# A change to a kernel

A Trainium2 kernel in raw Bass. Each change is traced through the code before it is run; then its result is given, and at the end why.

## The inputs

From the reference program:

~~~python
kernel_name = 'mk_audio_tower_d1_tok_audfeat512_r4_81dd2d'
~~~

The reference program's inputs, by name, type and shape:

~~~text
x: float32 [32, 125, 24]
L0_tok_W: float32 [128, 120]
L0_tok_b: float32 [128]
L0_tok_gamma: float32 [128]
L0_tok_beta: float32 [128]
L0_attn_Wq: float32 [128, 128]
L0_attn_bq: float32 [128]
L0_attn_Wk: float32 [128, 128]
L0_attn_bk: float32 [128]
L0_attn_Wv: float32 [128, 128]
L0_attn_bv: float32 [128]
L0_attn_Wo: float32 [128, 128]
L0_attn_bo: float32 [128]
L0_ffn_gate_w: float32 [16, 128]
L0_ffn_re_w1: float32 [16, 128, 512]
L0_ffn_re_b1: float32 [16, 512]
L0_ffn_re_w2: float32 [16, 512, 128]
L0_ffn_re_b2: float32 [16, 128]
L0_ffn_se_w1: float32 [2, 128, 512]
L0_ffn_se_b1: float32 [2, 512]
L0_ffn_se_w2: float32 [2, 512, 128]
L0_ffn_se_b2: float32 [2, 128]
~~~

## The kernel

This version passes the check below. Parts that the changes do not touch are left out, as marked.

~~~python
from contextlib import ExitStack
import concourse.bass as bass
from concourse import mybir
P = 128
F32 = mybir.dt.float32
ALU = mybir.AluOpType
ACT = mybir.ActivationFunctionType
AX = mybir.AxisListType
COLUMNS = [("tok_b", 1), ("tok_gamma", 1), ("tok_beta", 1), ("bk", 1), ("bq", 2),
           ("parity", 2), ("b1", 8), ("bv", 1)]
WIDE = [("wk", 128), ("wq", 128), ("wv", 128), ("wo", 128), ("gate", 16), ("ident", 128), ("head_of", 8),
        ("before", 128), ("every", 128), ("before_e", 256), ("numbers", 136), ("item_no", 128),
        ("region_at", 16), ("region_0", 16)]
ROWS = [("bo", 128), ("ones", 128)]
def spans(groups):
    at, out = 0, {}
    for name, width in groups:
        out[name] = (at, at + width)
        at += width
    return out, at
def count(n, most):
    if isinstance(n, int):
        return None if n <= 0 else min(n, most)
    return n
def build(nc, xT, tok_w, columns, wide, rows, re_w1, re_w2, se_w1, se_w2, re_b2, se_b2, re_b1, spare, out):
    D, B, T = xT.shape
    CTX = tok_w.shape[0] // D
    S = T - CTX + 1
    C = tok_w.shape[1]
    H, DH = 8, 16
    HP = 2 * DH
    G = H * HP // P
    E, _, F = re_w1.shape
    SH = se_w1.shape[0]
    EX = E + SH
    FB = F // P
    K = 4
    CB = 4
    NCH = B // CB
    QR = P // CB
    CW = CB * S
    N = B * S
    TS = P
    NT = (K * N + E * (TS - 1)) // TS
    WE = F + FB + FB * C
    U = 16
    R = 8
    PRE = 8
    GS = 4
    CAP = N + TS
    NULL_AT = E * CAP
    SPARE = 16
    WU = F + FB
    GATE_AT = 14
    NG = B // GS
    RANK_B = GATE_AT + GS - 6
    IN_LOOP = (B - 1 - RANK_B) // GS + 1
    LOW = S // 16 * 16
    MAGIC = 12582912.0
    BN_EPS = LN_EPS = 1e-5
    ATT_EPS = 1e-6
# ... lines 62 to 64 left out
    with ExitStack() as ctx:
        def sb(name, shape):
            return ctx.enter_context(nc.sbuf_tensor(name, shape, F32))
        def sem(name):
            return ctx.enter_context(nc.semaphore(name))
# ... lines 70 to 93 left out
        eps_col = sb("eps_col", [S, 1])
        xlnt = sb("xlnt", [P, 2, S])
        w_flat = sb("w_flat", [P, 34 * S])
        w_t = w_flat[:, 0:4 * WU].rearrange("p (n w) -> p n w", n=4)
# ... lines 98 to 101 left out
        hg_t = sb("hg_t", [P, 4, FB, TS])
        k_t = hg_t[:, :, :, :].rearrange("p n f t -> p (n f t)")[:, 0:4 * S].rearrange("p (n s) -> p n s", n=4)
        kden = sb("kden", [S, 2, H])
        krec = sb("krec", [S, 4, H])
        top_s = sb("top_s", [S, 4, H])
        q_t = sb("q_t", [P, 4, G, S])
        pad_v = sb("pad_v", [P, 4 * H * HP])
        v_pad = pad_v[0:S, :].rearrange("s (n h d) -> s n h d", n=4, h=H)
# ... lines 110 to 115 left out
        BE = B * E
# ... lines 117 to 132 left out
        place = ctx.enter_context(nc.sbuf_tensor("place", [S, B, 8], mybir.dt.uint32))
# ... lines 134 to 147 left out
        tile_step = sb("tile_step", [S, E])
        tail_at = sb("tail_at", [S, E])
        slot_f = sb("slot_f", [S, K, GS])
        slot_u = ctx.enter_context(nc.sbuf_tensor("slot_u", [S, K, B], mybir.dt.uint32))
        ids_u = ctx.enter_context(nc.sbuf_tensor("ids_u", [S, K, B], mybir.dt.uint32))
        tail_u = ctx.enter_context(nc.sbuf_tensor("tail_u", [1, E], mybir.dt.int32))
        tile_e = sb("tile_e", [1, NT])
        tile_row = sb("tile_row", [1, NT])
        tile_u = ctx.enter_context(nc.sbuf_tensor("tile_u", [1, NT], mybir.dt.int32))
        row_u = ctx.enter_context(nc.sbuf_tensor("row_u", [1, NT], mybir.dt.int32))
        b2_sb = store[:, 0:CB * C].rearrange("p (n c) -> p n c", n=CB)
        xg_ids = xg[:, :, :].bitcast(mybir.dt.uint32)
        yg = pad_v[:, 0:R * C].rearrange("p (n c) -> p n c", n=R)
        back = w_all[:, :, :].rearrange("p e w -> p (e w)")[0:S, 0:B * K * C].rearrange("s (b k c) -> s b k c", b=B, k=K)
        ordered = nc.dram_tensor("ordered", [NULL_AT + SPARE * TS, C + 1], F32, kind="Internal").ap()
        results = nc.dram_tensor("results", [K * N + 2 * SPARE * TS, C], F32, kind="Internal").ap()
        ident = wide_sb[:, wide_at["ident"][0]:wide_at["ident"][1]]
        ident_s = ident[0:S, 0:S]
        wk = wide_sb[:, wide_at["wk"][0]:wide_at["wk"][1]]
        wq = wide_sb[:, wide_at["wq"][0]:wide_at["wq"][1]]
        wv = wide_sb[:, wide_at["wv"][0]:wide_at["wv"][1]]
        wo = wide_sb[:, wide_at["wo"][0]:wide_at["wo"][1]]
        gate_w = wide_sb[:, wide_at["gate"][0]:wide_at["gate"][1]]
        head_of = wide_sb[:, wide_at["head_of"][0]:wide_at["head_of"][1]]
        before = wide_sb[0:S, wide_at["before"][0]:wide_at["before"][0] + S]
        every = wide_sb[0:S, wide_at["every"][0]:wide_at["every"][0] + S]
        before_e = wide_sb[0:S, wide_at["before_e"][0]:wide_at["before_e"][1]].rearrange("p (e f) -> p e f", e=E)
        numbers = wide_sb[:, wide_at["numbers"][0]:wide_at["numbers"][1]]
        item_no = wide_sb[0:S, wide_at["item_no"][0]:wide_at["item_no"][1]].rearrange("s (k b) -> s k b", k=K)
        region_at = wide_sb[0:S, wide_at["region_at"][0]:wide_at["region_at"][1]]
        region_0 = wide_sb[0:S, wide_at["region_0"][0]:wide_at["region_0"][1]]
        bo = rows_sb[0:1, row_at["bo"][0]:row_at["bo"][1]]
        ones = rows_sb[0:1, row_at["ones"][0]:row_at["ones"][0] + S]
        def column(name, n=0):
            at = col_at[name][0] + n
            return cols_sb[:, at:at + 1]
        ps = ctx.enter_context(nc.psum_tensor("ps", [P, 8, 512], F32))
        PT0, PT1, MA, MD = 4, 5, 6, 7
        V_AT, KS_AT, PR_AT, LG_AT = 0, C, 2 * C, 3 * C
        X_AT = 2 * S
        RK_AT = LG_AT + CB * E
        frames_in = [sem("frames_in0"), sem("frames_in1")]
        tokw_in = sem("tokw_in")
        params_in = sem("params_in")
        w_in = sem("w_in")
        stored = sem("stored")
        pads_zero = sem("pads_zero")
        tok_psum = sem("tok_psum")
        tok_sb = sem("tok_sb")
        tok_stats = sem("tok_stats")
        bn_step = sem("bn_step")
        bn_var = sem("bn_var")
        bn_log = sem("bn_log")
        bn_std = sem("bn_std")
        yt_sb = sem("yt_sb")
        y_psum = sem("y_psum")
        y_sb = sem("y_sb")
        y_stats = sem("y_stats")
        var1 = sem("var1")
        exp_table = sem("exp_table")
        rstd1_ok = sem("rstd1_ok")
        ln1_log = sem("ln1_log")
        null_in = sem("null_in")
        ln_step = sem("ln_step")
        ln_sum = sem("ln_sum")
        x_ln = sem("x_ln")
        x_t_psum = sem("x_t_psum")
        x_t_sb = sem("x_t_sb")
        bias_added = sem("bias_added")
        k_psum = sem("k_psum")
        k_sb = sem("k_sb")
        v_psum = sem("v_psum")
        ks_psum = sem("ks_psum")
        ks_read = sem("ks_read")
        ks_rec = sem("ks_rec")
        v_sb = sem("v_sb")
        s_psum = sem("s_psum")
        s_max = [sem("s_max0"), sem("s_max1")]
        s_top = [sem("s_top0"), sem("s_top1")]
        s_exp = [sem("s_exp0"), sem("s_exp1")]
        p_t_psum = [sem("p_t_psum0"), sem("p_t_psum1")]
        p_t_sb = [sem("p_t_sb0"), sem("p_t_sb1")]
        bo_psum = sem("bo_psum")
        bo_sb = sem("bo_sb")
        pv_psum = sem("pv_psum")
        o_kept = sem("o_kept")
        o_psum = sem("o_psum")
        o_rec = sem("o_rec")
        o_sb = sem("o_sb")
        o_t_psum = sem("o_t_psum")
        o_t_sb = sem("o_t_sb")
        pr_psum = sem("pr_psum")
        h2_sb = sem("h2_sb")
        h2_st = sem("h2_st")
        ln2_step = sem("ln2_step")
        var2 = sem("var2")
        ln2_log = sem("ln2_log")
        rstd2_ok = sem("rstd2_ok")
        x2_sb = sem("x2_sb")
        x2t_psum = sem("x2t_psum")
        x2t_sb = sem("x2t_sb")
        lg_psum = sem("lg_psum")
        lg_sb = sem("lg_sb")
        top_sb = sem("top_sb")
        place_sb = sem("place_sb")
        expert_sb = sem("expert_sb")
        pick_sb = sem("pick_sb")
        chosen_ok = sem("chosen_ok")
        rank_in = sem("rank_in")
        before_ok = sem("before_ok")
        ranks_psum = sem("ranks_psum")
        ranked = sem("ranked")
        hits_ok = sem("hits_ok")
        slot_sb = sem("slot_sb")
# ... lines 262 to 299 left out
        def after(eng, s, n, most=B, per=1):
            n = count(n, most)
            if n is not None:
                eng.wait_ge(s, n * per if per != 1 else n)
        def slots(slot, most, least):
            for i in range(-most, B - least):
                slot(i)
        def up_bank(c, n):
            return (6, 0, 1, 2, 3, 6, 0, 1)[n] if c == 0 else (n + 2) % 4
        def lives(b):
            return not isinstance(b, int) or 0 <= b < B
        def slots_of_tiles(eng, slot):
            cuts = [U, 3 * U, 6 * U, U + (NT - 2 - U) // U * U]
            for i in range(-2, U):
                slot(i, i % U)
            for n in range(len(cuts) - 1):
                with eng.Fori(cuts[n], cuts[n + 1] - (U - 1), U) as i:
                    for u in range(U):
                        slot(i + u, u)
            for i in range(cuts[-1], NT):
                slot(i, i % U)
        def rounds(t, r, of, first):
            return 16 * (t // of + first) if isinstance(t, int) else t * (16 // of) + (16 * first - 16 // of * r)
        def has(t):
            return not isinstance(t, int) or 0 <= t < NT
        PADS = 7
# ... lines 326 to 380 left out
        W_ALL = 16 * (E // 4 * (1 + FB) + 3)
# ... lines 382 to 393 left out
            def normalise(b):
                nc.gpsimd.tensor_scalar(x2_rows[:, b, 0:C], y_all[:, b, :], mean1[:, b:b + 1], rstd1[:, b:b + 1],
                                        ALU.subtract, ALU.mult).then_inc(x_ln, 1)
            def add_bias(b):
                pool.wait_ge(x_ln, b + 1)
                nc.gpsimd.tensor_tensor(y_all[:, b, :], y_all[:, b, :], bo_all[:, :], ALU.add).then_inc(bias_added, 1)
            def write_ids(q, k):
                if k == 0:
                    pool.wait_ge(slots_ok, q + 1)
                else:
                    pool.wait_ge(sorted_in[q % 2], 16 * GS * (q // 2 * K + k))
                seqs = slice(GS * q, GS * q + GS)
                nc.gpsimd.tensor_copy(row_ids[:, seqs, C], ids_u[:, k, seqs]).then_inc(ids_set, 1)
            def scatter(q, k, u):
                b = GS * q + u
                pool.indirect_dma_start(ordered, bass.IndirectOffsetOnAxis(ap=slot_u[:, k, b:b + 1], axis=0),
                                        x2_rows[:, b, :], None).then_inc(sorted_in[q % 2], 16)
# ... lines 411 to 427 left out
            def save(t):
                pool.wait_ge(yg_sb, t + 1)
                pool.indirect_dma_start(results, bass.IndirectOffsetOnAxis(ap=xg_ids[:, t % U, C:C + 1], axis=0),
                                        yg[:, t % R, :], None).then_inc(yg_out[t % R], 16)
            for t in range(NT):
                save(t)
            for c in range(NCH):
                pool.wait_ge(back_in[c], 32)
                for b in range(c * CB, (c + 1) * CB):
                    sc = nc.gpsimd.tensor_scalar(back[:, b, 1, :], back[:, b, 1, :], gate_v[:, 1, b:b + 1], None, ALU.mult)
                sc.then_inc(scaled_pool, 1)
        @block.tensor
        def _(pe):
            pe.wait_ge(tokw_in, 32)
            windows = frames.rearrange("p (b t) -> p b t", b=B)
            def tok_chunk(c, p):
                after(pe, tok_sb, c - 1, NCH)
                nc.tensor.matmul(ps[:, p, 0:CW], tokw_sb[:, :], windows[:, c * CB:(c + 1) * CB, 0:S],
                                 start=True, stop=True).then_inc(tok_psum, 1)
            for c in range(NCH):
                if c % (NCH // 2) == 0:
                    pe.wait_ge(frames_in[c // (NCH // 2)], 16 * CTX)
                tok_chunk(c, c % 2)
            pe.wait_ge(params_in, 32)
            for c in range(NCH):
                pe.wait_ge(yt_sb, c + 1)
                after(pe, y_sb, c - 1)
                for s in range(CB):
                    mm = nc.tensor.transpose(ps[0:S, 2 + c % 2, s * C:(s + 1) * C],
                                             yt[:, c % 2, s * S:(s + 1) * S], ident)
                mm.then_inc(y_psum, 1)
            nc.tensor.matmul(ps[0:1, MD, 0:C], column("bv"), wo, start=True, stop=False)
            nc.tensor.matmul(ps[0:1, MD, 0:C], ones[0:1, 0:1], bo, start=False, stop=True).then_inc(bo_psum, 1)
            pe.wait_ge(bo_sb, 1)
            nc.tensor.matmul(ps[0:S, MD, 0:C], ones, bo_v[:, :], start=True, stop=True).then_inc(bo_psum, 1)
            pe.wait_ge(bo_sb, 2)
            def ranks(g):
                pe.wait_ge(chosen_ok, g + 1)
                pe.wait_ge(before_ok, g + 1)
                nc.tensor.matmul(ps[0:S, MD, RK_AT:RK_AT + E], before, rank[:, :, GS - 1], start=True, stop=False)
                nc.tensor.matmul(ps[0:S, MD, RK_AT:RK_AT + E], every, before_now[:, g, :], start=False,
                                 stop=True).then_inc(ranks_psum, 1)
            def ma_free(i, last, x, k):
                for s, name, n in ((x_t_sb, "x", x), (k_sb, "k", k)):
                    if name in last or not 5 <= i < B+3:
                        after(pe, s, n)
            def md_free(i, last, p, r, s, v, l):
                for s, name, n in ((h2_sb, "p", p), (ranked, "r", r), (ks_read, "s", s), (v_sb, "v", v), (lg_sb, "l", l)):
                    if name in last or not 13 <= i < B+3:
                        if name == "l":
                            after(pe, s, n // CB, NCH)
                        elif name == "r":
                            after(pe, s, (n - RANK_B + GS - 1) // GS, IN_LOOP)
                        else:
                            after(pe, s, n)
            def pt0_free(i, last, w, a, o):
                for s, name, n in ((o_kept, "w", w), (p_t_sb[0], "a", a), (o_t_sb, "o", o)):
                    if name in last or not 8 <= i < B+5:
                        after(pe, s, n)
            def pt1_free(i, last, y, n, b):
                for s, name, n in ((x2t_sb, "y", y), (o_sb, "n", n), (p_t_sb[1], "b", b)):
                    if name in last or not 13 <= i < B+5:
                        after(pe, s, n)
            def up(c, n):
                e, fb = n // FB, n % FB
                if c > 0:
                    pe.wait_ge(f1_sb, c * SH * FB + n - 3)
                elif n == 0:
                    pe.wait_ge(w_in, W_ALL)
                    pe.wait_ge(x_t_sb, B)
                    pe.wait_ge(k_sb, B)
                elif n < 5:
                    pe.wait_ge(s_exp[(n - 1) // 2], B)
                else:
                    pe.wait_ge(f1_sb, n - 4)
                nc.tensor.matmul(ps[:, up_bank(c, n), 0:CW], w1_sb[:, e, fb * P:(fb + 1) * P],
                                 xt_all[:, bass.ts(c, CB), :], start=True, stop=True).then_inc(f1_psum, 1)
            def down(c, s):
                bank = 4 + c % 2 if c else 6
                if s == 0 and c == 0:
                    pe.wait_ge(f1_sb, 6)
                if s == 0 and c > 2:
                    pe.wait_ge(shared_sb, c - 1)
                for e in range(SH):
                    if s == 0:
                        pe.wait_ge(f1_sb, c * (SH * FB) + (e + 1) * FB)
                    for fb in range(FB):
                        mm = nc.tensor.matmul(ps[0:S, bank, s * C:(s + 1) * C], act_t[:, e, fb, s * S:(s + 1) * S],
                                              w2_sb[:, e, fb, :], start=(e == 0 and fb == 0),
                                              stop=(e == SH - 1 and fb == FB - 1))
                if s == CB - 1:
                    mm.then_inc(f2_psum, 1)
            def slot(i):
                if lives(i - 4):
                    b = i - 4
                    pe.wait_ge(x_ln, b + 1)
                    ma_free(i, "k", k=i - 4, x=i - 4)
                    nc.tensor.transpose(ps[:, MA, X_AT:X_AT + S], x2_rows[:, b, 0:C], ident_s).then_inc(x_t_psum, 1)
                if lives(i - 7):
                    b = i - 7
                    pe.wait_ge(p_t_sb[0], b + 1)
                    pe.wait_ge(v_sb, b + 1)
                    pt0_free(i, "o", o=i - 7, a=i - 6, w=i - 7)
                    for n in range(4):
                        mm = nc.tensor.matmul(ps[HP * n:HP * n + HP, PT0, 0 * S:1 * S],
                                              v_pad[:, b % 4, 0 + n, :], prob_t[:, b % 2, 0, n, :],
                                              start=True, stop=True)
                if lives(i - 8):
                    b = i - 8
                    pe.wait_ge(o_t_sb, b + 1)
                    md_free(i, "l", l=i - 12, v=i - 4, s=i - 5, p=i - 8, r=i - 8)
                    if b >= RANK_B and (b - RANK_B) % GS == 0:
                        ranks((b - RANK_B) // GS)
                    nc.tensor.matmul(ps[0:S, MD, PR_AT:PR_AT + C], o_t[:, b % 2, :], wo, start=True, stop=True).then_inc(pr_psum, 1)
                if lives(i - 7):
                    b = i - 7
                    pe.wait_ge(p_t_sb[1], b + 1)
                    pt0_free(i, "o", o=i - 7, a=i - 6, w=i - 7)
                    for n in range(4):
                        mm = nc.tensor.matmul(ps[HP * n:HP * n + HP, PT0, 1 * S:2 * S],
                                              v_pad[:, b % 4, 4 + n, :], prob_t[:, b % 2, 1, n, :],
                                              start=True, stop=True)
                    mm.then_inc(pv_psum, 1)
                if i == B + 8:
                    down(0, 1)
                if i == B + 9:
                    down(0, 2)
                    pe.wait_ge(ranked, IN_LOOP + 1)
                if i == B + 10:
                    down(0, 3)
                if i == B + 11:
                    up(1, 0)
                    up(1, 1)
                if lives(i - 12):
                    b = i - 12
                    pe.wait_ge(x2_sb, b + 1)
                    pt1_free(i, "b", b=i - 6, n=i - 7, y=i - 12)
                    nc.tensor.transpose(ps[:, PT1, 0:S], x2_rows[:, b, 0:C], ident_s).then_inc(x2t_psum, 1)
                if lives(i - 5):
                    b = i - 5
                    pe.wait_ge(k_sb, b + 1)
                    md_free(i, "pr", p=i - 7, r=i - 7, l=i - 12, v=i - 4, s=i - 5)
                    nc.tensor.matmul(ps[0:S, MD, KS_AT:KS_AT + H], k_t[:, b % 4, :], head_of, start=True, stop=True).then_inc(ks_psum, 1)
                if lives(i - 4):
                    b = i - 4
                    pe.wait_ge(x_t_sb, b + 1)
                    ma_free(i, "x", x=i - 3, k=i - 4)
                    nc.tensor.matmul(ps[:, MA, 0:S], wk, xlnt[:, b % 2, :], start=True, stop=True)
                    nc.tensor.matmul(ps[:, MA, S:2 * S], wq, xlnt[:, b % 2, :], start=True, stop=True).then_inc(k_psum, 1)
                if lives(i - 6):
                    b = i - 6
                    pe.wait_ge(s_exp[0], b + 1)
                    pt0_free(i, "w", w=i - 6, o=i - 7, a=i - 6)
                    for n in range(4):
                        mm = nc.tensor.transpose(ps[0:S, PT0, n * S:(n + 1) * S], prob[:, b % 2, 0, n, :], ident_s)
                    mm.then_inc(p_t_psum[0], 1)
                if i == B + 5:
                    up(0, 1)
                    up(0, 2)
                if lives(i - 4):
                    b = i - 4
                    pe.wait_ge(x_t_sb, b + 1)
                    md_free(i, "s", s=i - 4, p=i - 7, r=i - 7, l=i - 12, v=i - 4)
                    nc.tensor.matmul(ps[0:S, MD, V_AT:V_AT + C], xlnt[:, b % 2, :], wv, start=True, stop=True).then_inc(v_psum, 1)
                if lives(i - 7):
                    b = i - 7
                    pe.wait_ge(o_kept, b + 1)
                    pt1_free(i, "y", y=i - 11, b=i - 6, n=i - 7)
                    for g in range(G):
                        mm = nc.tensor.transpose(ps[0:S, PT1, g * P:(g + 1) * P], o_pad[:, b % 2, g, :], ident)
                    mm.then_inc(o_psum, 1)
                if i == B + 6:
                    up(0, 5)
                if lives(i - 5):
                    b = i - 5
                    pe.wait_ge(k_sb, b + 1)
                    after(pe, s_exp[0], b)
                    after(pe, s_exp[1], b)
                    for g in range(G):
                        for j in range(P // HP):
                            rows_j = slice(HP * j, HP * j + HP)
                            mm = nc.tensor.matmul(ps[0:S, j, g * S:(g + 1) * S], q_t[rows_j, b % 4, g, :], k_t[rows_j, b % 4, :],
                                                  start=True, stop=True)
                    mm.then_inc(s_psum, 1)
                if lives(i - 7):
                    b = i - 7
                    pe.wait_ge(o_sb, b + 1)
                    pt0_free(i, "a", a=i - 5, w=i - 6, o=i - 7)
                    nc.tensor.transpose(ps[:, PT0, 0:S], onorm[:, b % 2, :, :].rearrange("s h d -> s (h d)"),
                                        ident_s).then_inc(o_t_psum, 1)
                if i == B + 4:
                    up(0, 0)
                if i == B + 6:
                    up(0, 6)
                if lives(i - 6):
                    b = i - 6
                    pe.wait_ge(s_exp[1], b + 1)
                    pt1_free(i, "n", n=i - 6, y=i - 11, b=i - 6)
                    for n in range(4):
                        mm = nc.tensor.transpose(ps[0:S, PT1, n * S:(n + 1) * S], prob[:, b % 2, 1, n, :], ident_s)
                    mm.then_inc(p_t_psum[1], 1)
                if i == B + 5:
                    up(0, 3)
                    up(0, 4)
                if lives(i - 12):
                    b = i - 12
                    pe.wait_ge(x2t_sb, b + 1)
                    md_free(i, "v", v=i - 3, s=i - 4, p=i - 7, r=i - 7, l=i - 12)
                    nc.tensor.matmul(ps[0:S, MD, LG_AT + b % CB * E:LG_AT + b % CB * E + E], xt_all[:, b, :], gate_w,
                                     start=True, stop=True).then_inc(lg_psum, 1)
                if i == B + 6:
                    up(0, 7)
                if i == B + 7:
                    down(0, 0)
                if i == B + 8:
                    ranks(IN_LOOP)
            slots(slot, -4, -12)
            def totals():
                pe.wait_ge(ranked, NG)
                pe.wait_ge(before_ok, NG + 1)
                nc.tensor.matmul(ps[0:S, MD, 0:E], every, before_now[:, NG, :], start=True,
                                 stop=True).then_inc(totals_psum, 1)
            for c in range(1, PRE):
                for n in range(2 if c == 1 else 0, SH * FB):
                    up(c, n)
                    if c == 1 and n == FB - 1:
                        pe.wait_ge(lg_sb, NCH)
                        ranks(NG - 2)
                if c == 2:
# ... lines 657 to 659 left out
                if c == 1:
                    pe.wait_ge(ranked, NG - 1)
                    ranks(NG - 1)
            def slot(i, r):
                if has(i + 2):
                    t, q = i + 2, (r + 2) % U
                    pe.wait_ge(xg_in[q], rounds(t, q, U, 1))
                    if isinstance(t, int) and t == 0:
                        pe.wait_ge(ranked, NG)
                        pe.wait_ge(totals_ok, 1)
                        pe.wait_ge(shared_sb, 1)
                    after(pe, xg_sb, t - 1, NT)
                    nc.tensor.transpose(ps[:, 6 + q % 2, 0:TS], xg[:, q, 0:C], ident).then_inc(xg_psum, 1)
                if has(i + 1):
# ... lines 674 to 679 left out
                    for fb in range(FB):
                        mm = nc.tensor.matmul(ps[:, 2 + q % 2, fb * TS:(fb + 1) * TS], w_t[:, q % 4, fb * P:(fb + 1) * P],
                                              xg_t[:, q % 4, :], start=True, stop=True)
                    mm.then_inc(up_psum, 1)
                if has(i):
# ... lines 685 to 704 left out
            for c in range(NCH):
# ... lines 706 to 708 left out
                nc.tensor.matmul(sums, comb_t[:, c, :], b2_sb[:, :, :].rearrange("p n c -> p (n c)"),
                                 start=True, stop=False)
                for k in range(1, K):
                    if k == 1:
# ... lines 713 to 718 left out
        def _(act):
# ... lines 720 to 723 left out
            for c in range(NCH):
                act.wait_ge(tok_psum, c + 1)
                nc.scalar.activation(hid_t[:, c * CB:(c + 1) * CB, :].rearrange("p b s -> p (b s)"),
                                     ps[:, c % 2, 0:CW], ACT.Relu, bias=column("tok_b")).then_inc(tok_sb, 1)
            act.wait_ge(bn_var, 1)
            nc.scalar.activation(bn_t[:, 1:2], bn_t[:, 0:1], ACT.Ln).then_inc(bn_log, 1)
# ... lines 730 to 732 left out
            for c in range(NCH + 1):
                if c < NCH:
                    after(act, y_psum, c - 1)
                    nc.scalar.activation(yt[:, c % 2, :], hid_t[:, c * CB:(c + 1) * CB, :].rearrange("p b s -> p (b s)"),
                                         ACT.Identity, scale=bn_t[:, 2:3], bias=bn_t[:, 3:4]).then_inc(yt_sb, 1)
                if c > 0:
                    act.wait_ge(y_psum, c)
# ... lines 740 to 746 left out
            act.wait_ge(bo_psum, 1)
            nc.scalar.copy(bo_v[:, :], ps[0:1, MD, 0:C]).then_inc(bo_sb, 1)
            act.wait_ge(bo_psum, 2)
            nc.scalar.copy(bo_all[:, :], ps[0:S, MD, 0:C]).then_inc(bo_sb, 1)
            act.wait_ge(pads_zero, PADS)
            def gelu(c, n):
                act.wait_ge(f1_psum, c * (SH * FB) + n + 1)
                nc.scalar.activation(act_t[:, n // FB, n % FB, :], ps[:, up_bank(c, n), 0:CW], ACT.Gelu,
                                     bias=column("b1", n)).then_inc(f1_sb, 1)
            def slot(i):
                def exp(b, half):
                    act.wait_ge(s_top[half], b + 1)
                    after(act, p_t_psum[half], b - 1)
                    for n in range(4):
                        h = 4 * half + n
                        e = nc.scalar.activation(prob[:, b % 2, half, n, :],
                                                 ps[0:S, h // G, h % G * S:(h % G + 1) * S], ACT.Exp,
                                                 bias=top_s[:, b % 4, h:h + 1], scale=krec[:, b % 4, h:h + 1])
                    e.then_inc(s_exp[half], 1)
                def keep_prob_t(b, half):
                    act.wait_ge(p_t_psum[half], b + 1)
                    after(act, pv_psum, b - 1)
                    nc.scalar.copy(prob_t[:, b % 2, half, :, :].rearrange("s n t -> s (n t)"),
                                   ps[0:S, PT0 + half, 0:4 * S]).then_inc(p_t_sb[half], 1)
                if lives(i - 7):
                    b = i - 7
                    exp(b, 1)
                if lives(i - 7):
                    b = i - 7
                    keep_prob_t(b, 0)
                if lives(i - 9):
                    b = i - 9
                    if b % CB == CB - 1:
                        of = slice(b - CB + 1, b + 1)
                        act.wait_ge(var2, b // CB + 1)
                        nc.scalar.activation(rstd2[:, of], var2_all[:, of], ACT.Ln, scale=1.0 / C, bias=eps_col[:, 0:1]).then_inc(ln2_log, 1)
                        act.wait_ge(ln2_log, b // CB + 1)
                        nc.scalar.activation(rstd2[:, of], rstd2[:, of], ACT.Exp, scale=-0.5).then_inc(rstd2_ok, 1)
                if lives(i - 5):
                    b = i - 5
                    act.wait_ge(k_psum, b + 1)
                    after(act, s_psum, b - 3)
                    after(act, ks_psum, b - 3)
                    nc.scalar.activation(k_t[:, b % 4, :], ps[:, MA, 0:S], ACT.Relu, bias=column("bk"))
                    for g in range(G):
                        cp = nc.scalar.activation(q_t[:, b % 4, g, :], ps[:, MA, S:2 * S], ACT.Relu, bias=column("bq", g),
                                                  scale=column("parity", g))
                    cp.then_inc(k_sb, 1)
                if lives(i - 8):
                    b = i - 8
                    act.wait_ge(o_t_psum, b + 1)
                    after(act, pr_psum, b - 1)
                    nc.scalar.copy(o_t[:, b % 2, :], ps[:, PT0, 0:S]).then_inc(o_t_sb, 1)
                if lives(i - 7):
                    b = i - 7
                    keep_prob_t(b, 1)
                if lives(i - 4):
                    b = i - 4
                    act.wait_ge(x_t_psum, b + 1)
                    after(act, k_psum, b - 1)
                    after(act, v_psum, b - 1)
                    nc.scalar.copy(xlnt[:, b % 2, :], ps[:, MA, X_AT:X_AT + S]).then_inc(x_t_sb, 1)
                if lives(i - 6):
                    b = i - 6
                    exp(b, 0)
                if lives(i - 12):
                    b = i - 12
                    act.wait_ge(x2t_psum, b + 1)
                    nc.scalar.copy(xt_all[:, b, :], ps[:, PT1, 0:S]).then_inc(x2t_sb, 1)
                if i in (B + 6, B + 7):
                    for n in range(3) if i == B + 6 else range(3, SH * FB):
                        gelu(0, n)
            slots(slot, -4, -12)
            def gates():
                act.wait_ge(g_diff, 1)
                nc.scalar.activation(left[:, :, :], left[:, :, :], ACT.Exp).then_inc(g_exp, 1)
                nc.scalar.activation(gate_v[:, :, :], gate_v[:, :, :], ACT.Exp).then_inc(g_exp, 1)
                act.wait_ge(g_diff, 2)
                nc.scalar.activation(gate_v[:, :, :], gate_v[:, :, :], ACT.Exp).then_inc(g_exp, 1)
            for c in range(PRE):
                after(act, f2_psum, c, 10 ** 6)
                for n in range(SH * FB if c else 0):
                    gelu(c, n)
                if c == 4:
                    gates()
            def slot(i, r):
                if has(i + 1):
                    t, q = i + 1, (r + 1) % U
                    act.wait_ge(up_psum, t + 1)
                    after(act, down_psum, t - 3, NT)
                    for fb in range(FB):
                        g = nc.scalar.activation(hg_t[:, q % 4, fb, :], ps[:, 2 + q % 2, fb * TS:(fb + 1) * TS], ACT.Gelu,
                                                 bias=w_t[:, q % 4, F + fb:F + fb + 1])
                    g.then_inc(up_sb, 1)
            slots_of_tiles(act, slot)
            act.wait_ge(down_psum, NT)
            for h in range(2):
                act.wait_ge(cbt_psum, 2 * h + 2)
                nc.scalar.copy(comb_t[:, 4 * h:4 * h + 4, :].rearrange("p n s -> p (n s)"),
# ... lines 846 to 853 left out
        def _(dve):
# ... lines 855 to 864 left out
            dve.wait_ge(bn_std, 1)
            v.tensor_tensor(bn_t[:, 2:3], bn_t[:, 2:3], column("tok_gamma"), ALU.mult).then_inc(bn_step, 1)
            dve.wait_ge(bn_step, 2)
            v.scalar_tensor_tensor(bn_t[:, 3:4], bn_mv[:, 0:1], bn_t[:, 2:3], column("tok_beta"),
                                   ALU.mult, ALU.subtract).then_inc(bn_step, 1)
            dve.wait_ge(bn_step, 3)
# ... lines 871 to 894 left out
            def then(ins):
                steps[0] += 1
                ins.then_inc(gstep, 1)
                dve.wait_ge(gstep, steps[0])
            def join(c):
                of = slice(c * CB, (c + 1) * CB)
                dve.wait_ge(h2_st, (c + 1) * CB)
                v.tensor_tensor(mean2[:, of], st_all[:, of, 1], st_all[:, of, 4], ALU.add).then_inc(ln2_step, 1)
                v.tensor_tensor(half_gap[:, of], st_all[:, of, 1], st_all[:, of, 4], ALU.subtract).then_inc(ln2_step, 1)
                v.tensor_tensor(var2_all[:, of], st_all[:, of, 2], st_all[:, of, 5], ALU.add).then_inc(ln2_step, 1)
                dve.wait_ge(ln2_step, 5 * c + 3)
                v.tensor_scalar(mean2[:, of], mean2[:, of], 0.5, None, ALU.mult).then_inc(ln2_step, 1)
                v.scalar_tensor_tensor(half_gap[:, of], half_gap[:, of], 0.25 * C, half_gap[:, of],
                                       ALU.mult, ALU.mult).then_inc(ln2_step, 1)
                dve.wait_ge(ln2_step, 5 * c + 5)
                v.tensor_tensor(var2_all[:, of], var2_all[:, of], half_gap[:, of], ALU.add).then_inc(var2, 1)
            def add_before(g):
                dve.wait_ge(ranks_psum, g + 1)
                after(dve, hits_ok, g)
                v.tensor_tensor(within[:, :, :], rank[:, :, :].rearrange("s e b -> s b e"),
                                ps[0:S, MD, RK_AT:RK_AT + E].unsqueeze(1).broadcast_to([S, GS, E]),
                                ALU.add).then_inc(ranked, 1)
            def maxima(g):
                dve.wait_ge(lg_sb, g + 1)
                for b in range(GS * g, GS * g + GS):
                    v.max(out=top[:, b, :], in_=logits[:, b, :]).then_inc(top_sb, 1)
            def places(g, lo, hi):
                for b in range(GS * g + lo, GS * g + hi):
                    dve.wait_ge(top_sb, b + 1)
                    v.max_index(out=place[:, b, :], in_max=top[:, b, :], in_values=logits[:, b, :]).then_inc(place_sb, 1)
            def picks(g):
                seqs = slice(GS * g, GS * g + GS)
                dve.wait_ge(place_sb, GS * (g + 1))
                v.tensor_copy(expert_k[:, :, seqs], place[:, seqs, 0:K].rearrange("s b k -> s k b")).then_inc(expert_sb, 1)
                dve.wait_ge(expert_sb, g + 1)
                v.tensor_tensor(pick[:, :, seqs, :], expert_k[:, :, seqs].unsqueeze(3).broadcast_to([S, K, GS, E]),
                                numbers[0:S, 0:E].unsqueeze(1).unsqueeze(1).broadcast_to([S, K, GS, E]),
                                ALU.is_equal).then_inc(pick_sb, 1)
                dve.wait_ge(pick_sb, g + 1)
                after(dve, chosen_ok, g)
                v.tensor_reduce(chosen[:, :, :], pick[:, :, seqs, :].rearrange("s k b e -> s e b k"),
                                AX.X, ALU.add).then_inc(rank_in, 1)
            def count_up(g):
                dve.wait_ge(rank_in, g + 1)
                after(dve, ranks_psum, g)
                after(dve, ranked, g)
                v.tensor_tensor_scan(rank[:, :, :].rearrange("s e b -> s (e b)"),
                                     not_first[:, :, :].rearrange("s e b -> s (e b)"),
                                     chosen[:, :, :].rearrange("s e b -> s (e b)"), 0.0,
                                     ALU.mult, ALU.add).then_inc(chosen_ok, 1)
                dve.wait_ge(chosen_ok, g + 1)
                dve.wait_ge(before_ok, g + 1)
                v.tensor_tensor(before_now[:, g + 1, :], before_now[:, g, :], rank[:, :, GS - 1],
                                ALU.add).then_inc(before_ok, 1)
            def spread(g):
                dve.wait_ge(ranked, g + 1)
                after(dve, slot_sb, g)
                v.tensor_tensor(hits[:, :, :, :], pick[:, :, GS * g:GS * g + GS, :],
                                within[:, :, :].unsqueeze(1).broadcast_to([S, K, GS, E]), ALU.mult).then_inc(hits_ok, 1)
            def find_slots(g):
                dve.wait_ge(hits_ok, g + 1)
                after(dve, slots_ok, g)
                v.tensor_reduce(slot_f[:, :, :], hits[:, :, :, :], AX.X, ALU.add).then_inc(slot_sb, 1)
                dve.wait_ge(slot_sb, g + 1)
                v.tensor_copy(slot_u[:, :, GS * g:GS * g + GS], slot_f[:, :, :]).then_inc(slots_ok, 1)
            def gating(i):
                g, step = (i - GATE_AT) // GS, (i - GATE_AT) % GS
                if step == 0:
                    if 0 <= g - 1:
                        if g - 1 >= IN_LOOP:
                            add_before(g - 1)
                        spread(g - 1)
                    if 0 <= g < NG:
                        maxima(g)
                elif step == 1:
                    if 0 <= g - 1:
                        find_slots(g - 1)
                    if 0 <= g < NG:
                        places(g, 0, 3)
                elif 0 <= g < NG:
                    if step == 2:
                        places(g, 3, 4)
                        picks(g)
                    else:
                        count_up(g)
            def slot(i):
                def find_max(b, half):
                    dve.wait_ge(s_psum, b + 1)
                    after(dve, s_exp[half], b - 3)
                    v.tensor_reduce(top_s[:, b % 4, 4 * half:4 * half + 4].rearrange("s (j g) -> s j g", g=G),
                                    ps[0:S, 2 * half:2 * half + 2, 0:G * S].rearrange("s j (g t) -> s j g t", g=G),
                                    AX.X, ALU.max, negate=True).then_inc(s_max[half], 1)
                def scale_max(b, half):
                    of = slice(4 * half, 4 * half + 4)
                    dve.wait_ge(s_max[half], b + 1)
                    dve.wait_ge(ks_rec, b + 1)
                    v.tensor_tensor(top_s[:, b % 4, of], top_s[:, b % 4, of], krec[:, b % 4, of],
                                    ALU.mult).then_inc(s_top[half], 1)
# ... lines 993 to 1004 left out
                if lives(i - 11):
                    b = i - 11
                    if b % CB == CB - 1:
                        dve.wait_ge(lg_psum, b + 1)
                        v.tensor_copy(logits[:, b - CB + 1:b + 1, :].rearrange("s b e -> s (b e)"),
                                      ps[0:S, MD, LG_AT:LG_AT + CB * E]).then_inc(lg_sb, 1)
                if lives(i - 4):
                    b = i - 4
                    find_max(b, 1)
                if lives(i - 6):
                    b = i - 6
                    dve.wait_ge(pr_psum, b + 1)
                    dve.wait_ge(bias_added, b + 1)
                    v.tensor_tensor(y_all[:, b, :], ps[0:S, MD, PR_AT:PR_AT + C], y_all[:, b, :], ALU.add).then_inc(h2_sb, 1)
                    if b >= RANK_B and (b - RANK_B) % GS == 0:
                        add_before((b - RANK_B) // GS)
                if lives(i - 4):
                    b = i - 4
                    scale_max(b, 1)
                if lives(i - 6):
                    b = i - 6
                    dve.wait_ge(h2_sb, b + 1)
                    v.bn_stats(st_all[:, b, :], y_all[:, b, :]).then_inc(h2_st, 1)
                if lives(i - 5):
                    b = i - 5
                    dve.wait_ge(pv_psum, b + 1)
                    after(dve, o_psum, b - 1)
                    v.tensor_copy(o_pad[:, b % 2, :, :].rearrange("p g s -> p (g s)"), ps[:, PT0, 0:G * S]).then_inc(o_kept, 1)
                if lives(i - 6):
                    b = i - 6
                    if b % CB == CB - 1:
                        join(b // CB)
                if lives(i - 3):
                    b = i - 3
                    dve.wait_ge(ks_psum, b + 1)
                    after(dve, ks_rec, b - 1)
                    v.tensor_scalar(kden[:, b % 2, :], ps[0:S, MD, KS_AT:KS_AT + H], ATT_EPS, None, ALU.add).then_inc(ks_read, 1)
                gating(i)
                if lives(i - 2):
                    b = i - 2
                    dve.wait_ge(v_psum, b + 1)
                    after(dve, pv_psum, b - 3)
                    v.tensor_copy(v_pad[:, b % 4, :, 0:DH],
                                  ps[0:S, MD, V_AT:V_AT + C].rearrange("s (h d) -> s h d", d=DH)).then_inc(v_sb, 1)
                if lives(i - 5):
                    b = i - 5
                    dve.wait_ge(o_psum, b + 1)
                    o = ps[0:S, PT1, 0:H * HP].rearrange("s (h d) -> s h d", d=HP)
                    after(dve, o_sb, b - 1)
                    v.reciprocal(orec[:, b % 2, :], o[:, :, DH]).then_inc(o_rec, 1)
                if lives(i - 5):
                    b = i - 5
                    dve.wait_ge(o_rec, b + 1)
                    after(dve, o_t_psum, b - 1)
                    o = ps[0:S, PT1, 0:H * HP].rearrange("s (h d) -> s h d", d=HP)
                    v.tensor_tensor(onorm[:, b % 2, :, :], o[:, :, 0:DH], orec[:, b % 2, :].unsqueeze(2).broadcast_to([S, H, DH]),
                                    ALU.mult).then_inc(o_sb, 1)
                if lives(i - 3):
                    b = i - 3
                    dve.wait_ge(ks_read, b + 1)
                    after(dve, s_exp[0], b - 3)
                    after(dve, s_exp[1], b - 3)
                    v.reciprocal(krec[:, b % 4, :], kden[:, b % 2, :]).then_inc(ks_rec, 1)
            slots(slot, -2, -11)
            for i in range(B + 11, GATE_AT + GS * NG + 2):
                gating(i)
            def add_shared(c):
                dve.wait_ge(f2_psum, c + 1)
                seqs = y_all[:, c * CB:(c + 1) * CB, :].rearrange("s b c -> s (b c)")
                v.scalar_tensor_tensor(seqs, ps[0:S, 4 + c % 2 if c else 6, 0:CB * C], 1.0 / SH, seqs,
                                       ALU.mult, ALU.add).then_inc(shared_sb, 1)
            dve.wait_ge(x2_sb, B)
            dve.wait_ge(totals_psum, 1)
            v.tensor_copy(total[:, :], ps[0:S, 7, 0:E]).then_inc(total_sb, 1)
            dve.wait_ge(total_sb, 1)
            then(v.tensor_scalar(tail_at[:, :], total[:, :], 1.0, None, ALU.add))
            v.tensor_copy(tail_u[:, :], tail_at[0:1, :]).then_inc(totals_ok, 1)
            add_shared(0)
            then(v.tensor_tensor(total[:, :], total[:, :], region_at, ALU.subtract))
# ... lines 1084 to 1131 left out
            def weights(t, r):
                e = dve.value_load(tile_u[0:1, bass.ds(t, 1)], min_val=0, max_val=E - 1)
                after(dve, up_sb, t - 3, NT)
                v.tensor_copy(w_t[:, r % 4, :], w_all[:, e, 0:WU]).then_inc(w_t_sb, 1)
# ... lines 1136 to 1152 left out
            def turn_in(m):
                after(dve, cbt_psum, m, 10 ** 6)
                for p in range(2):
                    cp = v.tensor_copy(comb_b[:, p, :, 0:EX], comb[:, 8 * m + CB * p:8 * m + CB * p + CB, :])
                cp.then_inc(cb_sb, 1)
            for m in range(NCH // 2):
                turn_in(m)
# ... lines 1160 to 1169 left out
def kernel(**inputs):
# ... lines 1171 to 1175 left out
    H, DH = 8, 16
    C = a["L0_tok_W"].shape[0]
    E, _, F = a["L0_ffn_re_w1"].shape
    B, T, D = a["x"].shape
    f32 = np.float32
    def by_parity(w):
        o = np.zeros((2,) + w.shape, f32)
        for h in range(H):
            o[h % 2, ..., h * DH:(h + 1) * DH] = w[..., h * DH:(h + 1) * DH]
        return o
    S, K = T - a["L0_tok_W"].shape[1] // D + 1, 4
    NT = (K * B * S + E * (P - 1)) // P
    N, SPARES = B * S, 2 * E * P
# ... lines 1189 to 1220 left out
    args = [nc.dram_tensor(k, v.shape, mb.dt.from_np(v.dtype), kind="ExternalInput").ap() for k, v in arrays.items()]
    args.append(nc.dram_tensor("y", (B, S, C), mb.dt.float32, kind="ExternalOutput").ap())
# ... lines 1223 to 1225 left out
~~~

## The check

Each version is built for the chip and then run in the instruction-level simulator with its race detector on. The run must end, and the outputs must be finite and agree with the reference within bounds. A version can fail by a data race, a semaphore race, a deadlock, NaN or inf, wrong values, a read of memory that it has not written, or a refusal by the build. The simulator fills memory that was never written with NaN and refuses most reads of bytes that still belong to an earlier tile.

## Change 1, to the kernel above

~~~diff
--- before.py
+++ after.py
@@ -216,6 +216,7 @@
         bias_added = sem("bias_added")
         k_psum = sem("k_psum")
         k_sb = sem("k_sb")
+        q_sb = sem("q_sb")
         v_psum = sem("v_psum")
         ks_psum = sem("ks_psum")
         ks_read = sem("ks_read")
@@ -468,7 +469,7 @@
                 nc.tensor.matmul(ps[0:S, MD, RK_AT:RK_AT + E], every, before_now[:, g, :], start=False,
                                  stop=True).then_inc(ranks_psum, 1)
             def ma_free(i, last, x, k):
-                for s, name, n in ((x_t_sb, "x", x), (k_sb, "k", k)):
+                for s, name, n in ((x_t_sb, "x", x), (k_sb, "k", k), (q_sb, "k", k)):
                     if name in last or not 5 <= i < B+3:
                         after(pe, s, n)
             def md_free(i, last, p, r, s, v, l):
@@ -496,6 +497,7 @@
                     pe.wait_ge(w_in, W_ALL)
                     pe.wait_ge(x_t_sb, B)
                     pe.wait_ge(k_sb, B)
+                    pe.wait_ge(q_sb, B)
                 elif n < 5:
                     pe.wait_ge(s_exp[(n - 1) // 2], B)
                 else:
@@ -601,6 +603,7 @@
                 if lives(i - 5):
                     b = i - 5
                     pe.wait_ge(k_sb, b + 1)
+                    pe.wait_ge(q_sb, b + 1)
                     after(pe, s_exp[0], b)
                     after(pe, s_exp[1], b)
                     for g in range(G):
@@ -786,12 +789,10 @@
                     b = i - 5
                     act.wait_ge(k_psum, b + 1)
                     after(act, s_psum, b - 3)
-                    after(act, ks_psum, b - 3)
-                    nc.scalar.activation(k_t[:, b % 4, :], ps[:, MA, 0:S], ACT.Relu, bias=column("bk"))
                     for g in range(G):
                         cp = nc.scalar.activation(q_t[:, b % 4, g, :], ps[:, MA, S:2 * S], ACT.Relu, bias=column("bq", g),
                                                   scale=column("parity", g))
-                    cp.then_inc(k_sb, 1)
+                    cp.then_inc(q_sb, 1)
                 if lives(i - 8):
                     b = i - 8
                     act.wait_ge(o_t_psum, b + 1)
@@ -1042,6 +1043,10 @@
                 gating(i)
                 if lives(i - 2):
                     b = i - 2
+                    dve.wait_ge(k_psum, b + 1)
+                    after(dve, s_psum, b - 3)
+                    after(dve, ks_psum, b - 3)
+                    v.tensor_scalar(k_t[:, b % 4, :], ps[:, MA, 0:S], column("bk"), 0.0, ALU.add, ALU.max).then_inc(k_sb, 1)
                     dve.wait_ge(v_psum, b + 1)
                     after(dve, pv_psum, b - 3)
                     v.tensor_copy(v_pad[:, b % 4, :, 0:DH],
~~~

### Trace

1. The hunks in order.
- Hunk 1 adds semaphore `q_sb`.
- Hunk 2 adds `(q_sb, "k", k)` to `ma_free`, which guards PSUM bank `MA` = 6.
- Hunk 3 adds `pe.wait_ge(q_sb, B)` to `up(0, 0)`, which writes bank 6.
- Hunk 4 adds `pe.wait_ge(q_sb, b + 1)` before the score matmuls that read `q_t` and `k_t`.
- Hunk 5 removes from ScalarE the write of `k_t[:, b % 4, :]` and its wait `after(act, ks_psum, b - 3)`. The two `q_t` activations stay, now incrementing `q_sb`.
- Hunk 6 adds to VectorE, at `b = i - 2`, three waits and a `tensor_scalar` from `ps[:, MA, 0:S]` to `k_t`, incrementing `k_sb`.

2. Semaphore counts. `item_no` gives K*B = 128 with K = 4, so B = 32 and NCH = 8. `k_sb` had one increment per b from ScalarE and now has one per b from VectorE. `q_sb` has one per b from ScalarE, on the last g. Both end at 32, so `wait_ge(k_sb, B)` and `wait_ge(q_sb, B)` are reachable. Each semaphore has a single incrementing engine. One semaphore more should fit; part of the list is left out of the print.

3. Operand legality. `tensor_scalar(k_t, ps[:, MA, 0:S], column("bk"), 0.0, ALU.add, ALU.max)` has one PSUM tensor input, one [128, 1] fp32 pointer scalar, one immediate and an fp32 SBUF output. VectorE may read PSUM. The value is max(x + bk, 0), the same as Relu with bias bk. `column("tok_gamma")` is read from the same `cols_sb` by VectorE earlier, so the columns are loaded by then, provided the load covers the whole tile; the load lines are left out.

4. Does anything overwrite a `k_t` buffer still in use? For b = 0..3 the waits are no-ops. At b = 4 VectorE waits `s_psum` >= 1 and `ks_psum` >= 1, so both matmuls of b = 0, the previous owner of slot 0, are complete. At b = 31 it waits for 28, which is b = 27, slot 3. The removed ScalarE `ks_psum` wait guarded only `k_t`; `q_t` is read by the score matmuls alone, and `after(act, s_psum, b - 3)` stays. The reuse is covered.

5. Readers of `k_t` and `q_t`. The `ks_psum` matmul reads only `k_t` and waits `k_sb` >= b + 1. The score matmuls read both and now wait on both semaphores. This side closes.

6. Reuse of bank 6 by TensorE. In slot i the transpose into `X_AT` calls `ma_free(i, "k", k=i - 4, ...)`. At i = 10 that waits `k_sb` >= 6 and `q_sb` >= 6, thus both reads of b = 5, whose matmuls were issued in slot 9. The later `ma_free(i, "x", ...)` waits `x_t_sb`, and the k and q waits have already passed in that slot. `up(0, 0)` waits for all three at 32. TensorE never writes bank 6 beside either reader.

7. Is there a cycle? VectorE writes `k_t` for b in its slot b + 2. For b = 10 this is slot 12. Before it VectorE needs `pr_psum` for 6, `pv_psum` for 7 and `ks_psum` for 9, all issued in TensorE slot 14, and `k_psum` for 10. In slot 14 the TensorE order is pv and pr, then ks(9), then k(10), then v(10), then `o_psum`(7), scores(9), and the transpose that waits `o_sb`(7).
- ks(9) waits `k_sb` >= 10, from VectorE slot 11, already done.
- `o_sb`(7) comes in VectorE slot 12 after the new block, which needs only k(10) and v(10), both issued earlier in TensorE slot 14.
- TensorE slot 15 opens with `k_sb` >= 11, which VectorE slot 12 gives without needing slot 15.

8. The ends of the loop. At b = 0 VectorE slot 2 waits `k_psum` >= 1, from TensorE slot 4, whose start needs no `k_sb` (n = 0). At b = 31 VectorE slot 33 is inside `slots(slot, -2, -11)`, which runs 2..42. `up(0, 0)` stands in TensorE slot 36, while k(31) was issued in slot 35. No wait is circular in the printed lines; lines 993 to 1004 of the VectorE slot are left out.

9. Who reads bank 6 at one time? Before the change ScalarE was its only reader in this loop: `k_t`, `q_t` and the `xlnt` copy were in one queue. Now, after `k_psum` reaches b + 1, ScalarE reads `ps[:, MA, S:2 * S]` under `act.wait_ge(k_psum, b + 1)`, and VectorE reads `ps[:, MA, 0:S]` under `dve.wait_ge(k_psum, b + 1)`. Is there an edge between the two? VectorE's remaining waits are `s_psum` and `ks_psum` at b - 3, of older sequences. ScalarE's remaining wait is `s_psum` at b - 3. Neither waits on `q_sb` or `k_sb` of b.

10. Could an indirect edge order them? The reverse path from VectorE to ScalarE for b goes through `x_t_psum` of b + 1, which follows both reads. Before the q read, ScalarE runs `exp(b - 2, 1)` on `s_top[1]` >= b - 1, produced in VectorE slot b + 2 before the new block; that puts the k read of b - 1 before the q read of b, not the k read of b. Before its block VectorE has waited `pv_psum` for b - 3, which leads to `p_t_sb` of b - 3, older than the ScalarE work of b. The k and q reads of one b are unordered and follow the same event.

11. Is that a fault when both only read, at disjoint columns? The Trainium skill's PSUM page says two engines in one bank and 32-partition quadrant at once raise `PSUM_COLLISION`, a ScalarE read with a VectorE read included and disjoint columns included, and colliding readers mostly get wrong data. Both reads span all 128 partitions, so all four quadrants coincide. Two separate columns do not help.

12. Does the kernel elsewhere let the two engines share a bank? Scores are split by half: banks 0, 1 and banks 2, 3, with `exp` waiting `s_top[half]` after `find_max` of that half. `PT0` and `PT1` pass between ScalarE and VectorE only through TensorE phases guarded by `pt0_free` and `pt1_free`. `MD` is read by VectorE alone in the loop. The printed lines keep one engine per bank at a time, and the new pair is the first exception.

13. Weighing. Data values, buffer reuse, counts and the wait graph hold. The one open access is the VectorE read of `ps[:, MA, 0:S]` beside the ScalarE read of `ps[:, MA, S:2 * S]`, released by the same `k_psum` value with no edge between them, starting with b = 0. The forecast is a PSUM bank conflict on bank 6. The remaining doubt is whether the detector counts two reads as a conflict; if it does not, the version should pass.

Verdict before the run: it fails with a data race (chance of passing: 36 in 100).

### Result

The version failed with a data race.

~~~text
PsumBankConflict: PSUM bank conflict (core 0): Activation READ(ps) and the earlier DVE READ(ps) both use PSUM bank 6, partitions 0-31, and nothing orders them: the earlier instruction is DVE instruction #55 and engine Activation is only synchronized with DVE instructions through #53.
Prior Instruction I-12565 : DVE TensorScalarPtr wait:S[k_psum]>=1 out=[dt.float32@hg_t_set:[[2048, 128], [1, 121]]] in=[dt.float32@ps_set+3072:[[4096, 128], [1, 121]], dt.float32@cols_sb_set+3:[[17, 128], [1, 1]], 0] op0=AluOpType.add reverse0=False op1=AluOpType.max reverse1=False apply_transpose=False is_tensor_scalar_addr=False is_scalar_tensor_tensor=False is_tensor_tensor_scan=False negate_second_output=False  update:S[k_sb]++1
Current Instruction I-10672 : ACT Activation wait:S[k_psum]>=1 out=[dt.float32@q_t_set:[[968, 128], [1, 121]]] in=[dt.float32@ps_set+3193:[[4096, 128], [1, 121]], dt.float32@cols_sb_set+4:[[17, 128], [1, 1]], dt.float32@cols_sb_set+6:[[17, 128], [1, 1]], 0] func=ActivationFunctionType.Relu 
~~~

## Trying a fix

Step 9 found this fault: DVE #55 and the Activation read of bank 6 both wait only for `k_psum` >= 1, and Activation is synchronized through DVE #53 only. With both reads in bank 6, one must wait for the other; VectorE can wait for the `q_sb` count that already exists.

~~~diff
--- before.py
+++ after.py
@@ -1045,4 +1045,5 @@
                     b = i - 2
                     dve.wait_ge(k_psum, b + 1)
+                    dve.wait_ge(q_sb, b + 1)
                     after(dve, s_psum, b - 3)
                     after(dve, ks_psum, b - 3)
~~~

`q_sb` >= b + 1 puts both q reads before the k read, and `ma_free` already holds the next write for both. The new risk is a cycle. ScalarE reaches q of b through `p_t_psum[0]` of b - 2, which TensorE issues in slot b + 4 before it waits for `o_sb` of b - 3. `var2` and `s_top[1]` precede the new wait in VectorE slot b + 2. Left-out lines likely add no cycle, so a pass is expected. Chance of passing: 90 in 100.

The patched version passed the check.

The run confirms that waiting for `q_sb` before the k read removes the conflict and brings no deadlock in this build; the patched version was not run on a chip. The patch cures the fault. It gives up the overlap of the k read with the q reads of one b. `act.wait_ge(k_sb, b + 1)` before the q activations is another place, untested. The forecast's view of left-out lines was a guess.

## Why change 1 failed

The rule comes from the message, and the Trainium skill's PSUM page agrees: accesses by two engines to one bank and quadrant must be kept apart, even two reads at disjoint columns. Before change 1 both reads stood in ScalarE's in-order queue. On a chip the two reads could overlap, since one event releases both (not run): the page reports a `PSUM_COLLISION` error and mostly wrong data for colliding readers.

The trace in hindsight. The forecast was right. Steps 9 to 11 decided it and hold: no direct or indirect edge orders the k and q reads of one b, and the bank and quadrant rule applies to reads. The result settles the doubt in step 13: the detector counts two reads as a conflict, already at b = 0. Step 8 notes VectorE lines left out, and step 3 leaves the load of `cols_sb` on unseen lines; neither bears on the outcome, and the patched version, which also reads `column("bk")` on VectorE, passed.

To carry over. When part of a PSUM evacuation moves from one engine to another, check whether the part left behind accesses the same bank and any of the same quadrants with no wait that orders the two accesses; disjoint columns and read-only access do not make the pair safe.
